# A change to a kernel

A Trainium2 kernel in Tile. Each change is traced through the code before it is run; then its result is given, and at the end why.

## The inputs

From the reference program:

~~~python
kernel_name = 'mk_conv_preact_d4_conv_nhwc128_e787d1'
~~~

The reference program's inputs, by name, type and shape:

~~~text
x: float32 [2, 128, 128, 128]
L0_conv_Wq: float32 [128, 128]
L0_conv_bq: float32 [128]
L0_conv_Wk: float32 [128, 128]
L0_conv_bk: float32 [128]
L0_conv_Wv: float32 [128, 128]
L0_conv_bv: float32 [128]
L0_conv_Wp: float32 [128, 128]
L0_conv_bp: float32 [128]
L0_conv_bias_table: float32 [2209, 4]
L1_conv_w1: float32 [128, 128, 16, 2]
L1_conv_w2: float32 [128, 128, 16, 2]
L1_conv_ff_w0: float32 [128, 512]
L1_conv_ff_b0: float32 [512]
L1_conv_ff_w1: float32 [512, 128]
L1_conv_ff_b1: float32 [128]
L1_conv_ln_g: float32 [128]
L1_conv_ln_b: float32 [128]
L2_conv_Wf: float32 [128, 128]
L2_conv_bf: float32 [128]
L2_conv_Wi: float32 [128, 128]
L2_conv_bi: float32 [128]
L2_conv_Wd: float32 [128, 128]
L2_conv_bd: float32 [128]
L2_conv_A_real: float32 [64, 7, 7]
L2_conv_A_imag: float32 [64, 7, 7]
L2_conv_B_real: float32 [64, 7, 7]
L2_conv_B_imag: float32 [64, 7, 7]
L3_conv_W_in: float32 [512, 128]
L3_conv_conv_w: float32 [256, 1, 3, 3]
L3_conv_conv_b: float32 [256]
L3_conv_x_proj_w: float32 [4, 40, 256]
L3_conv_dt_proj_w: float32 [4, 256, 8]
L3_conv_dt_proj_b: float32 [4, 256]
L3_conv_A_logs: float32 [1024, 16]
L3_conv_Ds: float32 [1024]
L3_conv_ln_w: float32 [256]
L3_conv_ln_b: float32 [256]
L3_conv_W_out: float32 [128, 256]
~~~

## The kernel

This version passes the check below. Parts that the changes do not touch are left out, as marked.

~~~python
import math
from contextlib import ExitStack, contextmanager
import numpy as np
import concourse.bass as bass
import concourse.tile as tile
from concourse import mybir
F32 = mybir.dt.float32
AF = mybir.ActivationFunctionType
ALU = mybir.AluOpType
PSUM = bass.MemoryType.PSUM
DRAM = bass.MemoryType.DRAM
P = 128
NB = 2
C = 128
HW = 128
# ... lines 16 to 20 left out
class Consts:
    def __init__(self, ctx, tc, ins):
        nc = tc.nc
        pool = ctx.enter_context(tc.tile_pool(name="consts", bufs=1))
        self.ident = pool.tile([P, P], F32, name="ident")
        nc.sync.dma_start(self.ident, ins["c_ident"])
# ... lines 27 to 32 left out
def rsqrt_of(nc, out, in_, eps, mhalf):
    nc.gpsimd.tensor_scalar(out, in_, eps, None, ALU.add)
    nc.gpsimd.tensor_tensor(out, out, mhalf, ALU.pow)
def group_affine(tc, cs, small, psum, stats, scale, shift, tag, ps_tag="gn_ps"):
# ... lines 37 to 44 left out
    nc.vector.tensor_tensor(dev, mv[:, 0:1], mean, ALU.subtract)
    var = small.tile([P, 1], F32, name=f"gn_var_{tag}", tag="gn_var")
    nc.vector.scalar_tensor_tensor(var, dev, dev, mv[:, 1:2], ALU.mult, ALU.add)
# ... lines 48 to 52 left out
    nc.vector.tensor_scalar(shift, mean, scale, -1.0, ALU.mult, ALU.mult)
def halves_affine(tc, cs, small, psum, stats, scale, shift, tag):
# ... lines 55 to 59 left out
    nc.vector.tensor_tensor(low, cs.group[:, 0:half], cs.group[:, half:P], ALU.add)
    nc.vector.tensor_scalar(low, low, 0.5, None, ALU.mult)
# ... lines 62 to 65 left out
    def grouped(a, name):
        ps = psum.tile([P, 512], F32, name=f"hn_{name}_ps_{tag}", tag=f"hn_{name}_ps")
        nc.tensor.matmul(ps[:, 0:2], mat, a, start=True, stop=True)
        out = small.tile([P, 2], F32, name=f"hn_{name}_{tag}", tag=f"hn_{name}")
        nc.vector.tensor_copy(out, ps[:, 0:2])
# ... lines 71 to 78 left out
    nc.vector.tensor_tensor(dev, mv[:, :, 0], mean, ALU.subtract)
    nc.vector.tensor_tensor(dev, dev, dev, ALU.mult)
    nc.vector.tensor_tensor(dev, dev, mv[:, :, 1], ALU.add)
# ... lines 82 to 84 left out
    nc.vector.tensor_scalar(shift, mean, scale, -1.0, ALU.mult, ALU.mult)
# ... lines 86 to 104 left out
def layer0(tc, cs, ins, x, x1, stats1):
# ... lines 106 to 111 left out
    with ExitStack() as ctx:
# ... lines 113 to 115 left out
        two = pool("l0_two", 2)
        three = pool("l0_three", 3)
        ps_s = pool("l0_ps_s", 1, space=PSUM)
        ps_t = pool("l0_ps_t", 2, space=PSUM)
        ps_o = pool("l0_ps_o", 1, space=PSUM)
        ps_m = pool("l0_ps_m", 1, space=PSUM)
        wt = {}
        for k in ("q", "k", "v", "p"):
            wt[k] = w.tile([P, P], F32, name=f"w{k}T")
            nc.sync.dma_start(wt[k], ins[f"w{k}T"])
# ... lines 126 to 132 left out
        for h in range(NH):
            for r in range(4):
                for a in range(2):
# ... lines 136 to 140 left out
                    p0 = 96 - 32 * r
                    nc.scalar.dma_start(bias[p0 : p0 + 32, h, a], src)
# ... lines 143 to 146 left out
        rowps = ps_m.tile([P, 512], F32, name="rowps", tag="misc")
        nc.tensor.matmul(rowps[:, 0:P], bvx, wt["p"], start=True, stop=True)
        rowb = w.tile([P, P], F32, name="rowb")
        nc.vector.tensor_tensor(rowb, rowps[:, 0:P], bprow, ALU.add)
        def turned(a):
            return a.rearrange("p (a q) -> p a q", q=P)[:, :, ::-1]
# ... lines 153 to 160 left out
        def stats_group(b, blk, g, ps, tag):
            xl = stats[b, blk]
            tps = ps.tile([P, 4, P], F32, name=f"xt_{b}_{blk}_{g}", tag=tag)
            for j in range(4):
                nc.tensor.transpose(tps[:, j, :], xl[:, 4 * g + j, :], cs.ident)
            nc.vector.bn_stats(stats[b][:, blk * 2 + g, :], tps.rearrange("p a b -> p (a b)"))
        def normalise(b):
            sc = one.tile([P, 1], F32, name=f"sc0_{b}", tag=f"sc0_{b}")
            sh = one.tile([P, 1], F32, name=f"sh0_{b}", tag=f"sh0_{b}")
            group_affine(tc, cs, two, ps_m, stats[b], sc, sh, f"l0_{b}", "misc")
# ... lines 171 to 181 left out
        def strip_group(b, k, half, g, ps, tag):
            xl, flip = xs_[b, k, half]
            sc, sh = affine[b]
            tps = ps.tile([P, 4, P], F32, name=f"xq_{b}_{k}_{half}_{g}", tag=tag)
            for j in range(4):
                r = 4 * g + j
                nc.tensor.transpose(tps[:, j, :], xl[:, 7 - r if flip else r, :], cs.ident)
            r = 8 * half + 4 * g
            for n in range(2):
                src = tps.rearrange("p r (c n w) -> p c r n w", n=2, w=HS)[:, :, :, n]
                dst = xs_[b, k][:, n : n + NW, r : r + 4, HS * (1 - n) : HS * (2 - n)]
                nc.vector.tensor_scalar(dst, src, sc, sh, ALU.mult, ALU.add)
# ... lines 194 to 199 left out
        def keys(b, k, j):
# ... lines 201 to 203 left out
            kps = ps_m.tile([P, 512], F32, name=f"kps_{b}_{k}_{j}", tag="misc")
# ... lines 205 to 208 left out
            nc.vector.tensor_scalar(
                kc[b, k].rearrange("p a r c -> p (a r c)")[:, cols], kps[:, 0:384],
                bcol["k"], None, ALU.add,
            )
        def strip_now(b, k):
            for half in range(2):
                strip_load(b, k, half)
                for g in range(2):
                    strip_group(b, k, half, g, ps_t, "tps")
# ... lines 218 to 220 left out
        def values(b, k, j):
# ... lines 222 to 225 left out
            vps = ps_m.tile([P, 512], F32, name=f"vps_{b}_{k}_{j}", tag="misc")
# ... lines 227 to 231 left out
            (nc.scalar.copy if j % 2 else nc.vector.tensor_copy)(
# ... lines 233 to 235 left out
        held = {}
        def residual(m):
            b, wh, ww = wins[m]
            r0, c0 = wh * WS, ww * WS
            v = held.setdefault(m, {})
# ... lines 241 to 245 left out
            nc.gpsimd.tensor_tensor(
                xres, xres, rowb.unsqueeze(1).to_broadcast([P, 2, C]), ALU.add
            )
            v["xres"] = xres
        def queries(m):
            b, wh, ww = wins[m]
            v = held.setdefault(m, {})
            qps = ps_m.tile([P, 512], F32, name=f"qps_{m}", tag="misc")
# ... lines 254 to 264 left out
            nc.vector.tensor_scalar(
                turned(qT), qps[:, 0:256].rearrange("p (a q) -> p a q", q=P),
                bcol["q"], qscale, ALU.add, ALU.mult,
            )
            v["qT"] = qT
        def scores(u, g):
# ... lines 271 to 274 left out
            for h in range(NH):
# ... lines 276 to 281 left out
                v["sps", qt, g].append(sps)
        def biased(u, g, h):
# ... lines 284 to 292 left out
            nc.vector.tensor_tensor_reduce(
                blocks(v["s", qt][:, h, 512 * g : 512 * g + 512]), blocks(v["sps", qt, g][h]),
                bias[:, h, :, r0 : r0 + WS, :].rearrange("p a r c -> p a (r c)"),
                op0=ALU.add, op1=ALU.min, scale=-1.0, scalar=3.0e38,
# ... lines 297 to 308 left out
        def turn(u, c):
            m, qt = divmod(u, 2)
            h, g = divmod(c, 2)
            v = held[m]
            if c == 0:
                v["pT", qt] = two.tile([P, NH, 8, P], F32, name=f"pT_{u}", tag="pT")
            tps = ps_t.tile([P, 4, P], F32, name=f"tps_{u}_{c}", tag="tps")
            for j in range(4):
                k0 = (4 * g + j) * P
                nc.tensor.transpose(tps[:, j, :], v["s", qt][:, h, k0 : k0 + P], cs.ident)
            dst = v["pT", qt][:, h, 4 * g : 4 * g + 4, :]
            if g == 0 and h < 3:
                nc.vector.tensor_copy(dst, tps)
            else:
                nc.scalar.copy(dst, tps)
# ... lines 324 to 349 left out
        def spread(m):
            v = held[m]
            rps = ps_m.tile([P, 512], F32, name=f"rps_{m}", tag="misc")
            for qt in range(2):
                nc.tensor.transpose(
                    rps[:, qt * P : (qt + 1) * P], v["recx"][:, qt, :], cs.ident
                )
            rT = two.tile([P, 256], F32, name=f"rT_{m}", tag="rT")
            nc.scalar.copy(rT, rps[:, 0:256])
            v["rT"] = rT
        def weighted(m):
            v = held[m]
            aT = two.tile([P, 256], F32, name=f"aT_{m}", tag="aT")
            nc.vector.tensor_tensor(
                turned(aT), v["ops"].rearrange("p (a q) -> p a q", q=P),
                v["rT"].rearrange("p (a q) -> p a q", q=P), ALU.mult,
            )
            v["aT"] = aT
        def project(m):
# ... lines 369 to 371 left out
            pps = ps_m.tile([P, 512], F32, name=f"pps_{m}", tag="misc")
# ... lines 373 to 378 left out
            nc.vector.tensor_tensor(
                xo, pps[:, 0:256].rearrange("p (a c) -> p a c", c=C), v["xres"], ALU.add
# ... lines 381 to 386 left out
        def measure(m):
            b, wh, ww = wins[m]
            v = held.pop(m)
            xps = ps_m.tile([P, 512], F32, name=f"xps_{m}", tag="misc")
            for qt in range(2):
                nc.tensor.transpose(xps[:, qt * P : (qt + 1) * P], v["xo"][:, qt, :], cs.ident)
            nc.vector.bn_stats(stats1[b][:, wh * NW + ww, :], xps[:, 0:256])
        def background(u):
# ... lines 395 to 398 left out
            if k <= NW:
                if t in (0, 2):
                    strip_load(b, k, t // 2)
                if 1 <= t <= 4:
                    strip_group(b, k, (t - 1) // 2, (t - 1) % 2, ps_m, "misc")
# ... lines 404 to 407 left out
            if b + 1 < NB:
                if k <= NW:
# ... lines 410 to 413 left out
                    if 12 <= t:
                        j = t - 12
                        stats_group(b + 1, 2 * wh + j // 2, j % 2, ps_m, "misc")
                else:
# ... lines 418 to 421 left out
                    if 1 <= t <= 4:
                        stats_group(b + 1, 14 + (t - 1) // 2, (t - 1) % 2, ps_m, "misc")
# ... lines 424 to 427 left out
                    if 7 <= t <= 10:
                        strip_group(b + 1, 0, (t - 7) // 2, (t - 7) % 2, ps_m, "misc")
# ... lines 430 to 440 left out
        slots = 2 * len(wins)
        with in_order(tc):
            for blk in range(16):
                stats_load(0, blk)
                for g in range(2):
                    stats_group(0, blk, g, ps_t, "tps")
# ... lines 447 to 454 left out
            for u in range(-1, slots + 3):
                m, qt = divmod(u, 2)
                live = 0 <= u < slots
                ahead = 0 <= u + 1 < slots
# ... lines 459 to 475 left out
                for i in range(4):
                    if ahead:
                        biased(u + 1, 0, i)
                    if live:
                        turn(u, i)
# ... lines 481 to 484 left out
                if live:
                    turn(u, 4)
                if ahead:
                    scores(u + 1, 1)
                for i in range(4):
                    if ahead:
                        biased(u + 1, 1, i)
                    if live and i < 3:
                        turn(u, 5 + i)
# ... lines 494 to 498 left out
                if second:
                    spread(m)
# ... lines 501 to 511 left out
def layer1(tc, cs, ins, x1, x2, stats1, stats2):
    nc = tc.nc
    NM, NCOMP, HID = 16, 32, 512
    with ExitStack() as ctx:
# ... lines 516 to 524 left out
        for d in range(2):
            t = w.tile([P, 4096], F32, name=f"wsp{d}")
            nc.scalar.dma_start(t, ins[f"L1_conv_w{d + 1}"].rearrange("i o k r -> i (o k r)"))
            wsp.append(t.rearrange("i (o k r) -> i o k r", k=NM, r=2))
# ... lines 529 to 540 left out
        with tc.tile_pool(name="l1_gn_ps", bufs=1, space=PSUM) as gps:
# ... lines 542 to 544 left out
        nc.vector.tensor_scalar(sh0, sh, math.sqrt(HW), None, ALU.mult)
        for b in range(NB):
            gts = []
            with tc.tile_pool(name=f"l1_x_{b}", bufs=3) as xpool, \
                 tc.tile_pool(name=f"l1_f_{b}", bufs=2) as fpool, \
                 tc.tile_pool(name=f"l1_psa_{b}", bufs=2, space=PSUM) as psa:
                for d in range(2):
                    f = fpool.tile([P, 48, HW], F32, name=f"f_{b}_{d}", tag="f")
                    for blk in range(8):
                        n0 = blk * 16
                        xl = xpool.tile([P, 16, C], F32, name=f"xd_{b}_{d}_{blk}", tag="xd")
# ... lines 556 to 570 left out
                    nc.vector.tensor_scalar(f[:, 0, :], f[:, 0, :], sh0[:, b : b + 1], None, ALU.add)
# ... lines 572 to 584 left out
                    for g in range(8):
                        tps = psa.tile([P, 4, P], F32, name=f"gtp_{b}_{d}_{g}", tag="gtps")
                        for j in range(4):
                            n0 = 4 * (4 * g + j)
                            nc.tensor.transpose(
                                tps[:, j, :], gm[:, n0 : n0 + 4, :].rearrange("o n k -> o (n k)"), cs.ident
                            )
                        if g % 2:
                            nc.vector.tensor_copy(gt[:, 4 * g : 4 * g + 4, :], tps)
                        else:
                            nc.scalar.copy(gt[:, 4 * g : 4 * g + 4, :], tps)
                    gts.append(gt)
            with tc.tile_pool(name=f"l1_acc_{b}", bufs=1) as accp, \
                 tc.tile_pool(name=f"l1_m_{b}", bufs=2) as mp, \
                 tc.tile_pool(name=f"l1_psb_{b}", bufs=2, space=PSUM) as psb, \
                 tc.tile_pool(name=f"l1_psc_{b}", bufs=1, space=PSUM) as psc:
                acc = accp.tile([P, HW, HW], F32, name=f"acc_{b}")
                for d in (1, 0):
                    for g in range(32):
# ... lines 604 to 607 left out
                        if d == 1:
                            nc.scalar.copy(
                                acc[:, :, 4 * g : 4 * g + 4].rearrange("o h w -> o w h"), ips
                            )
                        else:
                            part = acc[:, 4 * g : 4 * g + 4, :]
                            nc.vector.tensor_tensor(part, part, ips, ALU.add)
                for tb in range(32):
# ... lines 616 to 633 left out
                    nc.vector.tensor_tensor(h2, ops, wide(rows["ff_b1"]), ALU.add)
# ... lines 635 to 641 left out
                    for r in range(4):
                        nc.vector.tensor_scalar(
                            h2[:, r, :], h2[:, r, :], mv[:, r, 0:1], rstd[:, r : r + 1],
                            ALU.subtract, ALU.mult,
                        )
                    nc.gpsimd.tensor_tensor(xr, xr, wide(rows["ln_b"]), ALU.add)
                    nc.vector.tensor_tensor(h2, h2, wide(rows["ln_g"]), ALU.mult)
                    xo = mp.tile([P, 4, C], F32, name=f"xo1_{t}", tag="xo1")
                    nc.vector.tensor_tensor(xo, h2, xr, ALU.add)
                    xps = psc.tile([P, 4, P], F32, name=f"xps1_{t}", tag="xps1")
                    for r in range(4):
                        nc.tensor.transpose(xps[:, r, :], xo[:, r, :], cs.ident)
# ... lines 654 to 656 left out
                    nc.scalar.copy(xT, xps)
                    nc.sync.dma_start(x2[b, :, 512 * tb : 512 * tb + 512], xT)
def layer2(tc, cs, ins, x2, x3, stats2, stats3):
    nc = tc.nc
    HC = C // 2
    N = 512
    STEPS = HW * HW // (2 * N)
    with ExitStack() as ctx:
# ... lines 665 to 667 left out
        two = pool("l2_two", 2)
# ... lines 669 to 671 left out
        for j, k in enumerate("fid"):
            nc.scalar.dma_start(wcat[:, j, :], ins[f"L2_conv_W{k}"])
            h = ins[f"L2_conv_b{k}"]
            for p0 in (0, HC):
                nc.scalar.dma_start(
                    bcol[p0 : p0 + HC, j, :], bass.AP(h.tensor, h.offset, [[1, HC], [HC, 2]])
# ... lines 678 to 683 left out
        nc.vector.tensor_scalar(minus, cs.ident, -1.0, None, ALU.mult)
        ker = w.tile([P, 2, 2, HC], F32, name="ker")
        nc.gpsimd.memset(ker, 0.0)
        for j, k in enumerate("AB"):
# ... lines 688 to 693 left out
            nc.vector.tensor_scalar(ker[64:113, j, 1, :], ker[64:113, j, 1, :], -1.0, None, ALU.mult)
# ... lines 695 to 697 left out
        with tc.tile_pool(name="l2_gn_ps", bufs=1, space=PSUM) as gps:
            for b in range(NB):
# ... lines 700 to 703 left out
                for r in range(2):
                    cols = slice(r * HC, (r + 1) * HC)
                    for p0 in (0, HC):
                        nc.tensor.matmul(
                            aps[p0 : p0 + HC, r, :], cs.ident[:, cols], st, start=True, stop=True
                        )
                        for j in range(3):
                            nc.tensor.matmul(
                                bps[p0 : p0 + HC, j, r : r + 1], wcat[:, j, cols], st[:, 1:2],
# ... lines 713 to 715 left out
                nc.vector.tensor_tensor(bias[:, b], bcol, bps, ALU.add)
                nc.vector.tensor_scalar(bias[:, b, 0], bias[:, b, 0], 2.0, None, ALU.add)
                nc.vector.tensor_scalar(wg[:, b], wcat, st[:, 0:1], None, ALU.mult)
        ps_g = pool("l2_ps_g", 2, space=PSUM)
        ps_a = pool("l2_ps_a", 1, space=PSUM)
        ps_s = pool("l2_ps_s", 1, space=PSUM)
        halves = ((0, 0), (HC, 1))
        held = {}
# ... lines 724 to 730 left out
        def tile_of(i, name, shape, pl=one, tag=None):
            held.setdefault(i, {})[name] = t = pl.tile(shape, F32, name=f"{name}_{i}", tag=tag or f"l2{name}")
            return t
        D, W, H = [P, 2, NB, N], [P, NB, N], [P, N]
        def load(i):
            xT = tile_of(i, "xT", [P, NB, 2 * N], two)
            p0 = 2 * N * i
            for b in range(NB):
                nc.sync.dma_start(xT[:, b, :], x2[b, :, p0 : p0 + 2 * N])
            tab = tile_of(i, "tab", [P, 2 * N])
            nc.sync.dma_start(tab, ins["c_fft"][:, p0 : p0 + 2 * N])
        def load_halves(i):
            xh = tile_of(i, "xh", D, three)
            for q, h in halves:
                p0 = 2 * N * i + N * h
                for r in range(2):
                    nc.sync.dma_start(
                        xh[q : q + HC, r],
                        x2[:, r * HC : (r + 1) * HC, p0 : p0 + N].rearrange("b c n -> c b n"),
                    )
        def store(i):
            xh = held[i]["xh"]
            for q, h in halves:
                p0 = 2 * N * i + N * h
                for r in range(2):
                    nc.sync.dma_start(
                        x3[:, r * HC : (r + 1) * HC, p0 : p0 + N].rearrange("b c n -> c b n"),
                        xh[q : q + HC, r],
                    )
        def kernels(i, j, name):
            ps = tile_of(i, name, [P, 2, N], ps_a, "l2aps")
            for r in range(2):
                for q, h in halves:
                    nc.tensor.matmul(
                        ps[q : q + HC, r, :], ker[:, j, r, :], held[i]["tab"][:, h * N : (h + 1) * N],
                        start=True, stop=True,
                    )
            return ps
        def gate(i, j, r):
            ps = tile_of(i, f"g{j}{r}", W, ps_g, "l2gps")
            for b in range(NB):
                for q, h in halves:
                    nc.tensor.matmul(
                        ps[q : q + HC, b, :], wg[:, b, j, r * HC : (r + 1) * HC],
# ... lines 775 to 779 left out
        def front(i):
            h = lambda n: held[i][n]
            def a1():
                ps = kernels(i, 0, "aps")
                A.activation(tile_of(i, "sq", [P, 2, N]), ps, AF.Square)
            def a2():
                V.tensor_tensor(tile_of(i, "mag", H), h("sq")[:, 0], h("sq")[:, 1], ALU.add)
            def a3():
                A.activation(h("mag"), h("mag"), AF.Sqrt, bias=eps_col)
            def a4():
                V.tensor_scalar(tile_of(i, "rec", H), h("mag"), 1e-8, None, ALU.add)
# ... lines 791 to 794 left out
            def a7():
                V.scalar_tensor_tensor(h("rec"), h("mag"), 0.95, h("rec"), ALU.mult, ALU.mult)
            def a8():
                V.tensor_tensor(tile_of(i, "ar", [P, 2, N], two), h("aps"), over(h("rec"), 2), ALU.mult)
            def a9():
                A.activation(tile_of(i, "sq", [P, 2, N]), h("ar"), AF.Square)
            def a10():
                V.tensor_tensor(tile_of(i, "al", H, two), h("sq")[:, 0], h("sq")[:, 1], ALU.add)
                kernels(i, 1, "bps")
            def a11():
                A.copy(tile_of(i, "br", [P, 2, N]), h("bps"))
# ... lines 806 to 813 left out
            def d1(r):
                if r == 0:
                    tile_of(i, "e", D)
                gated(i, 2, r, h("e"), AF.Abs)
# ... lines 818 to 825 left out
            def d4(r):
                if r == 0:
                    tile_of(i, "up", D)
                A.activation(h("up")[:, r], h("e")[:, r], AF.Identity, bias=one_col)
            def d5(r):
                if r == 0:
                    tile_of(i, "ln", D)
                A.activation(h("ln")[:, r], h("up")[:, r], AF.Ln)
            def c5():
                V.scalar_tensor_tensor(h("e"), h("up"), -1.0, h("e"), ALU.add, ALU.subtract)
            def d6(r):
                ps = tile_of(i, f"sp{r}", W, ps_s, "l2sps")
                for b in range(NB):
                    nc.tensor.matmul(ps[:, b], cs.ident, h("s")[:, r, b], start=True, stop=False)
                    nc.tensor.matmul(ps[:, b], cs.ident, h("ln")[:, r, b], start=False, stop=False)
                    nc.tensor.matmul(ps[:, b], minus, h("e")[:, r, b], start=False, stop=True)
            def d7(r):
                V.scalar_tensor_tensor(h("ig")[:, r], h(f"sp{r}"), 0.1, h("ig")[:, r], ALU.mult, ALU.mult)
# ... lines 844 to 851 left out
            def v1():
                V.tensor_tensor(tile_of(i, "v", D, two), h("xn"), both(h("br")[:, 0]), ALU.mult)
            def v2():
                V.tensor_tensor(h("xn"), h("xn"), both(h("br")[:, 1]), ALU.mult)
            def v3():
                V.tensor_tensor(h("v")[:, 0], h("v")[:, 0], h("xn")[:, 1], ALU.subtract)
            def v4():
                V.tensor_tensor(h("v")[:, 1], h("v")[:, 1], h("xn")[:, 0], ALU.add)
            def v5():
                V.tensor_tensor(h("v"), h("v"), h("ig"), ALU.mult)
# ... lines 862 to 869 left out
        def back(i):
# ... lines 871 to 878 left out
            M, AD, SU = ALU.mult, ALU.add, ALU.subtract
            def last(r):
                ps = tile_of(i, f"xs{r}", W, ps_s, "l2sps")
                for n in range(NB):
                    nc.tensor.matmul(ps[:, n], cs.ident, v["xh"][:, r, n], start=True, stop=False)
                    nc.tensor.matmul(ps[:, n], cs.ident, v["hv"][:, r, n], start=False, stop=False)
                    nc.tensor.matmul(ps[:, n], cs.ident, v["m1"][:, r, n], start=False, stop=True)
                A.copy(v["xh"][:, r], ps)
            def measure(r):
                for n in range(NB):
                    V.bn_stats(stats3[n][:, r * STEPS + i, :], v[f"xs{r}"][:, n])
                if r == 1:
                    store(i)
# ... lines 892 to 951 left out
def layer3_conv(tc, cs, ins, x3, xs, xst, sc, sh):
# ... lines 953 to 955 left out
    with ExitStack() as ctx:
        pool = lambda name, bufs, **kw: ctx.enter_context(tc.tile_pool(name=name, bufs=bufs, **kw))
        w = pool("l3a_w", 1)
        two = pool("l3a_two", 2)
        three = pool("l3a_three", 3)
        ps_t = pool("l3a_ps_t", 2, space=PSUM)
        ps_z = pool("l3a_ps_z", 2, space=PSUM)
        ps_c = pool("l3a_ps_c", 2, space=PSUM)
# ... lines 964 to 971 left out
        nc.vector.tensor_tensor(
            cw, cw, win.unsqueeze(1).to_broadcast([P, most, 256]), ALU.mult
        )
        for b in range(NB):
            for hg in range(4):
# ... lines 977 to 985 left out
                while r < end:
# ... lines 987 to 991 left out
                    p0 = r - 32 * hg + 1
                    nc.scalar.activation(
                        xpad[:, p0 : p0 + n, 1:129], xl[:, 0:n, :], AF.Identity,
# ... lines 995 to 998 left out
                for e in range(2):
# ... lines 1000 to 1004 left out
                    for r in range(0, 34, 4):
# ... lines 1006 to 1011 left out
                        nc.scalar.copy(xz[:, r : r + n, 1:129], zps[:, 0:n, :])
                    xwe = three.tile([P, 4, 32, 32], F32, name=f"xw_{t}", tag="xw")
                    xw.append(xwe)
                    for g in range(4):
# ... lines 1016 to 1026 left out
                        for tap in range(MATS[e], TAPS):
                            dy, dx = tap // 3, tap % 3
                            r = 8 * g + dy
                            nc.vector.scalar_tensor_tensor(
                                acc, xz[:, r : r + 8, dx : dx + HW], cv[:, tap, e : e + 1],
                                cps if tap == MATS[e] else acc, ALU.mult, ALU.add,
                            )
                        nc.scalar.activation(
                            xwe[:, :, 8 * g : 8 * g + 8, :].rearrange("p g r w -> p r g w"),
                            acc.rearrange("p r (g w) -> p r g w", w=32),
                            AF.Silu, bias=cb[:, e : e + 1],
                        )
                for wg in range(4):
                    t = f"{b}_{hg}_{wg}"
                    xv = two.tile([P, 2, 32, 32], F32, name=f"xv_{t}", tag="xv")
                    for e in range(2):
                        nc.scalar.copy(xv[:, e], xw[e][:, wg].rearrange("p h w -> p w h"))
                        nc.sync.dma_start(
                            xs[0, b, hg, wg, :, e, :], xw[e][:, wg].rearrange("p h w -> p (h w)")
                        )
                        nc.sync.dma_start(
                            xs[1, b, hg, wg, :, e, :], xv[:, e].rearrange("p w h -> p (w h)")
                        )
                    xt = two.tile([P, 8, 256], F32, name=f"xt_{t}", tag="xt")
                    for g in range(4):
                        tps = ps_t.tile([P, 2, 2, P], F32, name=f"xtps_{t}_{g}", tag="x3t")
                        for j in range(2):
                            for e in range(2):
                                h0 = 4 * (2 * g + j)
                                nc.tensor.transpose(
                                    tps[:, j, e, :],
                                    xw[e][:, wg, h0 : h0 + 4, :].rearrange("p h w -> p (h w)"),
                                    cs.ident,
                                )
                        nc.scalar.copy(
                            xt[:, 2 * g : 2 * g + 2, :], tps.rearrange("p j e d -> p j (e d)")
                        )
                    nc.sync.dma_start(xst[b, hg, wg].rearrange("(t p) d -> p t d", p=P), xt)
def layer3_scan(tc, cs, ins, xs, xst, yc, ys):
    nc = tc.nc
    NS, DR, NX, T = 16, 8, 40, 512
    with ExitStack() as ctx:
        pool = lambda name, bufs, **kw: ctx.enter_context(tc.tile_pool(name=name, bufs=bufs, **kw))
        w = pool("l3b_w", 1)
        one = pool("l3b_one", 1)
        two = pool("l3b_two", 2)
        three = pool("l3b_three", 3)
        four = pool("l3b_four", 4)
# ... lines 1075 to 1081 stand in the diff
        )
        sel = w.tile([P, 32], F32, name="sel")
        nc.sync.dma_start(sel, ins["c_sel32"])
        xpw = w.tile([P, 4, 2, NX], F32, name="xpw")
        for k in range(4):
            nc.sync.dma_start(xpw[:, k], ins["x_projT"][k].rearrange("(e p) c -> p e c", p=P))
        dtw = w.tile([65, 4, 256], F32, name="dtw")
        nc.sync.dma_start(dtw, ins["dt_ext"])
        xds = []
        for i in range(2):
            t = w.tile([65, T], F32, name=f"xd{i}")
            nc.gpsimd.memset(t, 0.0)
            nc.gpsimd.memset(t[64:65, :], 1.0)
            xds.append(t)
        dsk = w.tile([P, 2, 2, 2], F32, name="dsk")
        nc.sync.dma_start(dsk.rearrange("p a b c -> p (a b c)"), cols_of(ins["L3_conv_Ds"], 1024))
        nc.vector.tensor_tensor(dsk[:, 0], dsk[:, 0], dsk[:, 1], ALU.add)
        na = w.tile([P, 4, 32], F32, name="na")
        nc.sync.dma_start(na, ins["A_logs_t"])
        nc.scalar.activation(na, na, AF.Exp)
        nc.vector.tensor_scalar(na, na, -1.0, None, ALU.mult)
        parts = [
            (b, order + 2 * back, s, sub)
            for b in range(NB)
            for order in range(2)
            for back in range(2)
            for s in (range(15, -1, -1) if back else range(16))
            for sub in ((1, 0) if back else (0, 1))
        ]
        zero = w.tile([P, NB, 4, 32], F32, name="states")
        nc.gpsimd.memset(zero, 0.0)
        states = {(b, k): zero[:, b, k] for b in range(NB) for k in range(4)}
        held = {}
        def tag_of(i):
            return "_".join(map(str, parts[i]))
        def place(i):
            b, k, s, sub = parts[i]
            return b, (s % 4, s // 4) if k % 2 else (s // 4, s % 4)
        def load_x(i):
            b, k, s, sub = parts[i]
            _, (hg, wg) = place(i)
            xc = four.tile([P, 2, T], F32, name=f"xc_{tag_of(i)}", tag="xc")
            nc.sync.dma_start(xc, xs[k % 2, b, hg, wg, :, :, sub * T : sub * T + T])
            held[i] = {"xc": xc}
        def load_u(i):
            b, k, s, sub = parts[i]
            _, (hg, wg) = place(i)
            ut = one.tile([P, 4, 256], F32, name=f"ut_{tag_of(i)}", tag="ut")
            px = xst[b, hg, wg]
            if k % 2:
                cols = px.rearrange("(h t w) d -> w h t d", h=32, w=4)
                for w4 in range(4):
                    nc.sync.dma_start(
                        ut[32 * w4 : 32 * w4 + 32], cols[w4, :, 4 * sub : 4 * sub + 4, :]
                    )
            else:
                nc.sync.dma_start(
                    ut, px.rearrange("(t p) d -> p t d", p=P)[:, 4 * sub : 4 * sub + 4, :]
                )
            held[i]["ut"] = ut
        def project(e):
            def f(i):
                k = parts[i][1]
                v = held[i]
                if e == 0:
                    v["xps"] = ps_m.tile([P, T], F32, name=f"xdps_{tag_of(i)}", tag="misc")
                nc.tensor.matmul(
                    v["xps"][0:NX, :], xpw[:, k, e, :], v["xc"][:, e, :],
                    start=(e == 0), stop=(e == 1),
                )
            return f
        def projected(i):
            v = held[i]
            xd = xds[i % 2]
            nc.scalar.copy(xd[0:NX, :], v["xps"][0:NX, :])
            v["cd"] = dr.tile([NS, T], F32, name=f"cd_{tag_of(i)}", tag="cd")
            nc.sync.dma_start(v["cd"], xd[DR + NS : NX, :])
            v["xd"] = xd
        def turn_b(i):
            v = held[i]
            v["bps"] = ps_m.tile([P, 4, NX], F32, name=f"btps_{tag_of(i)}", tag="misc")
            for j in range(4):
                nc.tensor.transpose(
                    v["bps"][:, j, :], v["xd"][0:NX, j * P : (j + 1) * P], cs.ident[0:NX, 0:NX]
                )
        def turned_b(i):
# ... lines 1168 to 1188 stand in the diff
            v = held[i]
            up = one.tile([P, 2, T], F32, name=f"up_{tag_of(i)}", tag="up")
            nc.vector.tensor_scalar(up, v["ae"], 1.0, None, ALU.add)
            v["up"] = up
        def softplus_c(i):
            v = held[i]
# ... lines 1195 to 1220 stand in the diff
            dd = dr.tile([2, P, T], F32, name=f"dd_{t}", tag="dd")
            nc.sync.dma_start(dd.rearrange("e p t -> p e t"), v["dl"])
            db = two.tile([P, 8, T], F32, name=f"db_{t}", tag="db")
            for n in range(4):
                src = bass.AP(dd.tensor, dd.offset, [[T, 32], [32 * T, 8], [1, T]])
                nc.sync.dma_start(db[32 * n : 32 * n + 32], src)
            cb = two.tile([P, 4, T], F32, name=f"cb_{t}", tag="cb")
            cd = v["cd"]
            for n in range(4):
                src = bass.AP(cd.tensor, cd.offset + n * T, [[0, 32], [4 * T, 4], [1, T]])
                nc.sync.dma_start(cb[32 * n : 32 * n + 32], src)
            v["db"], v["cb"] = db, cb
# ... lines 1233 to 1255 stand in the diff
                yf = one.tile([P, 2, T], F32, name=f"yf_{tag_of(i)}", tag="yf")
                nc.sync.dma_start(yf, yc[b, k - 2, s, sub])
                held[i]["yf"] = yf
        def skip(e):
            def f(i):
                k = parts[i][1]
                v = held[i]
                if e == 0:
                    v["ysb"] = one.tile([P, 2, T], F32, name=f"ysb_{tag_of(i)}", tag="ysb")
                ysb, yps = v["ysb"], v["yps"]
                if k < 2:
                    nc.vector.scalar_tensor_tensor(
                        ysb[:, e, :], v["xc"][:, e, :], dsk[:, 0, k, e : e + 1], yps[e],
                        ALU.mult, ALU.add,
                    )
                else:
                    nc.vector.tensor_tensor(ysb[:, e, :], v["yf"][:, e, :], yps[e], ALU.add)
            return f
        def pixels_of(i):
            b, k, s, sub = parts[i]
            i0 = 8 * s + 4 * sub
            if k % 2 == 0:
                return ys[b, 0].rearrange("(i j) d -> j i d", j=P)[:, i0 : i0 + 4, :]
            return ys[b, 1].rearrange("(j i) d -> j i d", i=P)[:, i0 : i0 + 4, :]
        def unturn(g):
            def f(i):
                b, k, s, sub = parts[i]
                if k < 2:
                    if g == 0:
# ... lines 1285 to 1319 stand in the diff
                i, rest = divmod(g - r, 8)
                if where == place and rest == 0 and 0 <= i < len(parts):
                    step(i)
        def exponentials(g):
            i, s = divmod(g, 8)
            q, e = divmod(s, 2)
            k = parts[i][1]
            da = three.tile([P, 4, T], F32, name=f"da_{tag_of(i)}_{s}", tag="da")
            for j in range(4):
                c = 8 * q + 4 * e + j
                nc.scalar.activation(
                    da[:, j, :], held[i]["db"][:, 4 * e + j, :], AF.Exp, scale=na[:, k, c : c + 1]
                )
            held[i][("da", s)] = da
        def products(g):
            i, s = divmod(g, 8)
            q, half = divmod(s, 2)
            v = held[i]
            but = five.tile([P, 2, 8, 4, 32], F32, name=f"but_{tag_of(i)}_{s}", tag="but")
            v[("but", q, half)] = but
            bt = v["bt"]
            du = v["du"].rearrange("p t (g c) -> p t g c", c=32)
            for j in range(2):
                tb = 2 * half + j
                for n in range(4):
                    c = DR + 4 * q + n
                    if n == 3 and (tb < 3 or q % 2):
                        nc.gpsimd.tensor_tensor(
                            but[:, j, :, n, :], du[:, tb],
                            bt[:, tb, c : c + 1].unsqueeze(2).to_broadcast([P, 8, 32]), ALU.mult,
                        )
                    else:
                        nc.scalar.activation(
                            but[:, j, :, n, :], du[:, tb], AF.Copy, scale=bt[:, tb, c : c + 1]
                        )
        def sums(g):
            i, s = divmod(g, 8)
            q, e = divmod(s, 2)
            v = held[i]
            if q == 0:
                v.setdefault("yps", {})[e] = ps_y.tile(
                    [P, T], F32, name=f"yps_{tag_of(i)}_{e}", tag=f"yps{e}"
# ... lines 1362 to 1366 left out
                    start=(q == 0), stop=(q == 3),
                )
        def tiles(g):
            i, s = divmod(g, 8)
            q, e = divmod(s, 2)
            b, k, _, _ = parts[i]
            rev = k >= 2
            v = held[i]
            state = states[(b, k)]
            da = v.pop(("da", s))
            hs = three.tile([P, 4, T], F32, name=f"hs_{tag_of(i)}_{s}", tag="hs")
            c0 = 8 * q + 4 * e
            for j in range(4):
                ups = ps_u.tile([P, T], F32, name=f"ups_{tag_of(i)}_{s}_{j}", tag="ups")
                for tb in range(4):
                    nc.tensor.transpose(
                        ups[:, tb * P : (tb + 1) * P],
                        v[("but", q, tb // 2)][:, tb % 2, 4 * e + j].rearrange("p n c -> p (n c)"),
                        cs.ident,
                    )
                o, a, u = hs[:, j, :], da[:, j, :], ups
                if rev:
                    o, a, u = o[:, ::-1], a[:, ::-1], u[:, ::-1]
                nc.vector.tensor_tensor_scan(
                    o, a, u, state[:, c0 + j : c0 + j + 1], ALU.mult, ALU.add
                )
                at(g, j)
            v[("hs", s)] = hs
        def kept(g):
            i, s = divmod(g, 8)
            b, k, _, _ = parts[i]
            hs = held[i][("hs", s)]
            last = hs[:, :, 0:1] if k >= 2 else hs[:, :, T - 1 : T]
            nc.scalar.copy(states[(b, k)][:, 4 * s : 4 * s + 4].unsqueeze(2), last)
        def weighted(g):
            i, s = divmod(g, 8)
            v = held[i]
            hs = v[("hs", s)]
            nc.gpsimd.tensor_tensor(
                hs, hs, v["cb"][:, s // 2, :].unsqueeze(1).to_broadcast([P, 4, T]), ALU.mult
# ... lines 1407 to 1413 stand in the diff
                if 0 <= g - 1 < slots:
                    kept(g - 1)
                at(g, "mid")
                if 0 <= g + 2 < slots:
                    products(g + 2)
                if 0 <= g - 1 < slots:
                    weighted(g - 1)
                if 0 <= g < slots:
                    tiles(g)
                else:
                    for j in range(4):
                        at(g, j)
                if 0 <= g - 2 < slots:
                    sums(g - 2)
                at(g, "end")
def layer3_out(tc, cs, ins, x3, ys, out, sc, sh):
    nc = tc.nc
    D = 256
    T = 4 * HW
    with ExitStack() as ctx:
        pool = lambda name, bufs, **kw: ctx.enter_context(tc.tile_pool(name=name, bufs=bufs, **kw))
        w = pool("l3c_w", 1)
        two = pool("l3c_two", 2)
        four = pool("l3c_four", 6)
        ps = pool("l3c_ps", 2, space=PSUM)
        wz = w.tile([P, D], F32, name="wz")
        nc.sync.dma_start(wz, ins["winT"][:, 256:512])
        wo = w.tile([P, 2, C], F32, name="wo")
        nc.sync.dma_start(wo, ins["woutT"].rearrange("(e p) c -> p e c", p=P))
        lnw = w.tile([P, 2], F32, name="lnw")
        nc.sync.dma_start(lnw, cols_of(ins["L3_conv_ln_w"], D))
        lnb = w.tile([P, 2], F32, name="lnb")
        nc.sync.dma_start(lnb, cols_of(ins["L3_conv_ln_b"], D))
        held = {}
        def load(m):
            b, it = divmod(m, 32)
            xl = four.tile([P, T], F32, name=f"xl3_{m}", tag="xl3")
            nc.sync.dma_start(xl, x3[b, :, T * it : T * it + T])
            ys2 = []
            for k in range(2):
# ... lines 1454 to 1457 left out
                ys2.append(y)
            held[m] = {"xl": xl, "y": ys2[0], "y2": ys2[1]}
        def join(m):
            v = held[m]
            nc.vector.tensor_tensor(v["y"], v["y"], v["y2"], ALU.add)
        def normal(m):
            v = held[m]
            b = m // 32
            v["xT"] = two.tile([P, T], F32, name=f"xT3_{m}", tag="xT3")
# ... lines 1467 to 1469 left out
        def gate(m):
            v = held[m]
            z = two.tile([P, 2, T], F32, name=f"z_{m}", tag="z")
            for e in range(2):
                zps = ps.tile([P, T], F32, name=f"zps_{m}_{e}", tag="zps")
# ... lines 1475 to 1479 left out
        def norm(m):
# ... lines 1481 to 1489 left out
            for r in range(4):
                nc.vector.tensor_scalar(
                    y[:, r, :], y[:, r, :], mv[:, r, 0:1], rstd[:, r : r + 1],
                    ALU.subtract, ALU.mult,
                )
        def weigh(m):
            v = held[m]
            yT = two.tile([P, 2, T], F32, name=f"yT_{m}", tag="yT")
            for e in range(2):
                yps = ps.tile([P, 4, P], F32, name=f"yTp_{m}_{e}", tag="yTp")
                for r in range(4):
                    nc.tensor.transpose(
                        yps[:, r, :], v["y"][:, r, e * P : (e + 1) * P], cs.ident
# ... lines 1503 to 1507 left out
            nc.vector.tensor_tensor(yT, yT, v["z"], ALU.mult)
            v["yT"] = yT
        def project(m):
            v = held.pop(m)
            b, it = divmod(m, 32)
            ops = ps.tile([P, 4, C], F32, name=f"ops3_{m}", tag="ops3")
            for r in range(4):
                px = slice(r * P, (r + 1) * P)
                nc.tensor.matmul(ops[:, r, :], v["xl"][:, px], cs.ident, start=True, stop=False)
# ... lines 1517 to 1521 left out
            nc.scalar.copy(xo, ops)
# ... lines 1523 to 1529 left out
def program(tc, ins, out):
    nc = tc.nc
    with ExitStack() as ctx:
        dram = ctx.enter_context(tc.tile_pool(name="scratch", bufs=1, space=DRAM))
        cs = Consts(ctx, tc, ins)
# ... lines 1535 to 1550 left out
        with tc.tile_pool(name="l3_gn", bufs=2) as small, \
             tc.tile_pool(name="l3_gn_ps", bufs=1, space=PSUM) as gps:
# ... lines 1553 to 1557 left out
def constants():
# ... lines 1559 to 1564 left out
    two = np.where(k == 0, 1.0, 2.0)
    idft = np.concatenate([(co * two).T, (-si * np.where(k == 0, 0.0, 2.0)).T], axis=0)
# ... lines 1567 to 1590 left out
def laid_out(inputs):
    a = {n: np.asarray(inputs[n]) for n in _RAW}
    g = lambda n: np.asarray(inputs[n])
    for k in "qkvp":
        a[f"w{k}T"] = g(f"L0_conv_W{k}").T
    tab = g("L0_conv_bias_table")
    a["table_rev"] = np.concatenate([tab[-8:], tab[:1841]], axis=0)[::-1].T
    for k in "AB":
        for r in ("real", "imag"):
            a[f"ker_{k}_{r}"] = g(f"L2_conv_{k}_{r}").reshape(64, 49).T
    a["winT"] = g("L3_conv_W_in").T
    a["conv_w_t"] = g("L3_conv_conv_w").reshape(256, 9).T
# ... lines 1603 to 1609 left out
    a["woutT"] = g("L3_conv_W_out").T
# ... lines 1611 to 1627 left out
~~~

## The check

Each version is built for the chip and then run in the instruction-level simulator with its race detector on. The run must end, and the outputs must be finite and agree with the reference within bounds. A version can fail by a data race, a semaphore race, a deadlock, NaN or inf, wrong values, a read of memory that it has not written, or a refusal by the build. The simulator fills memory that was never written with NaN and refuses most reads of bytes that still belong to an earlier tile. Tile gives a tile its slot at its first write; tiles of one tag take their slots in the order in which the code first writes them, while other ready work may be reordered; a deadlock over slots is found when the kernel is built.

## Change 1, to the kernel above

~~~diff
--- before.py
+++ after.py
@@ -1075,7 +1075,7 @@
         five = pool("l3b_five", 5)
         ps_u = pool("l3b_ps_u", 3, space=PSUM)
         ps_y = pool("l3b_ps_y", 1, space=PSUM)
-        ps_m = pool("l3b_ps_m", 3, space=PSUM)
+        ps_m = pool("l3b_ps_m", 1, space=PSUM)
         dr = pool("l3b_dr", 3, space=DRAM)
         tc.keep_in_program_order(
             nc.scalar.preload_act_table_set("natural_log_exp_and_others")
@@ -1168,21 +1168,22 @@
             v = held[i]
             v["bt"] = two.tile([P, 4, NX], F32, name=f"bt_{tag_of(i)}", tag="bt")
             nc.vector.tensor_copy(v["bt"], v["bps"])
+        def two_banks(i, name):
+            return ps_m.tile([P, 2, T], F32, name=f"{name}_{tag_of(i)}", tag="pair")
         def ranks(e):
             def f(i):
                 k = parts[i][1]
                 v = held[i]
-                ps = ps_m.tile([P, T], F32, name=f"dtps_{tag_of(i)}_{e}", tag="misc")
+                if e == 0:
+                    v["dps"] = two_banks(i, "dtps")
                 nc.tensor.matmul(
-                    ps, dtw[:, k, e * P : (e + 1) * P], v["xd"], start=True, stop=True
-                )
-                v.setdefault("dps", []).append(ps)
+                    v["dps"][:, e], dtw[:, k, e * P : (e + 1) * P], v["xd"], start=True, stop=True
+                )
             return f
         def softplus_a(i):
             v = held[i]
             ae = one.tile([P, 2, T], F32, name=f"ae_{tag_of(i)}", tag="ae")
-            for e in range(2):
-                nc.scalar.activation(ae[:, e, :], v["dps"][e], AF.Abs)
+            nc.scalar.activation(ae, v["dps"], AF.Abs)
             nc.scalar.activation(ae, ae, AF.Exp, scale=-1.0)
             v["ae"] = ae
         def softplus_b(i):
@@ -1195,26 +1196,17 @@
             dl = one.tile([P, 2, T], F32, name=f"dl_{tag_of(i)}", tag="dl")
             nc.scalar.activation(dl, v["up"], AF.Ln)
             v["dl"] = dl
-        def softplus_d(e):
-            def f(i):
-                v = held[i]
-                ps = v["dps"][e]
-                nc.vector.scalar_tensor_tensor(ps, ps, 0.0, v["ae"][:, e, :], ALU.max, ALU.add)
-            return f
-        def softplus_e(e):
-            def f(i):
-                v = held[i]
-                ps = v["dps"][e]
-                nc.vector.scalar_tensor_tensor(
-                    ps, v["up"][:, e, :], -1.0, ps, ALU.add, ALU.subtract
-                )
-            return f
-        def softplus_f(e):
-            def f(i):
-                v = held[i]
-                dl = v["dl"][:, e, :]
-                nc.vector.tensor_tensor(dl, dl, v["dps"][e], ALU.subtract)
-            return f
+        def softplus_d(i):
+            v = held[i]
+            ps = v["dps"]
+            nc.vector.scalar_tensor_tensor(ps, ps, 0.0, v["ae"], ALU.max, ALU.add)
+        def softplus_e(i):
+            v = held[i]
+            ps = v["dps"]
+            nc.vector.scalar_tensor_tensor(ps, v["up"], -1.0, ps, ALU.add, ALU.subtract)
+        def softplus_f(i):
+            v = held[i]
+            nc.vector.tensor_tensor(v["dl"], v["dl"], v["dps"], ALU.subtract)
         def spread(i):
             v = held[i]
             t = tag_of(i)
@@ -1233,23 +1225,21 @@
         def turn(g):
             def f(i):
                 v = held[i]
-                tps = ps_m.tile([P, 2, 2, P], F32, name=f"dltps_{tag_of(i)}_{g}", tag="misc")
+                if g == 0:
+                    v["tps"] = two_banks(i, "dltps")
                 for j in range(2):
                     for e in range(2):
                         p0 = (2 * g + j) * P
-                        nc.tensor.transpose(tps[:, j, e, :], v["dl"][:, e, p0 : p0 + P], cs.ident)
-                v.setdefault("tps", []).append(tps)
+                        nc.tensor.transpose(
+                            v["tps"][:, g, 256 * j + P * e : 256 * j + P * e + P],
+                            v["dl"][:, e, p0 : p0 + P], cs.ident,
+                        )
             return f
-        def turned(g):
-            def f(i):
-                v = held[i]
-                if g == 0:
-                    v["du"] = two.tile([P, 4, 256], F32, name=f"du_{tag_of(i)}", tag="du")
-                nc.vector.tensor_tensor(
-                    v["du"][:, 2 * g : 2 * g + 2, :], v["ut"][:, 2 * g : 2 * g + 2, :],
-                    v["tps"][g].rearrange("p j e d -> p j (e d)"), ALU.mult,
-                )
-            return f
+        def turned(i):
+            v = held[i]
+            v["du"] = two.tile([P, 4, 256], F32, name=f"du_{tag_of(i)}", tag="du")
+            flat = lambda a: a.rearrange("p t d -> p (t d)")
+            nc.vector.tensor_tensor(flat(v["du"]), flat(v["ut"]), flat(v["tps"]), ALU.mult)
         def load_forth(i):
             b, k, s, sub = parts[i]
             if k >= 2:
@@ -1285,35 +1275,35 @@
                         nc.sync.dma_start(yc[b, k, s, sub], held.pop(i)["ysb"])
                     return
                 v = held[i]
-                tps = ps_m.tile([P, 2, 2, P], F32, name=f"ytps_{tag_of(i)}_{g}", tag="misc")
+                if g == 0:
+                    v["ytps"] = two_banks(i, "ytps")
                 for j in range(2):
                     for e in range(2):
                         p0 = (2 * g + j) * P
-                        nc.tensor.transpose(tps[:, j, e, :], v["ysb"][:, e, p0 : p0 + P], cs.ident)
-                v.setdefault("ytps", []).append(tps)
+                        nc.tensor.transpose(
+                            v["ytps"][:, g, 256 * j + P * e : 256 * j + P * e + P],
+                            v["ysb"][:, e, p0 : p0 + P], cs.ident,
+                        )
             return f
         def store(i):
             if parts[i][1] < 2:
                 return
             v = held.pop(i)
             yt = one.tile([P, 4, 256], F32, name=f"yt_{tag_of(i)}", tag="yt")
-            for g in range(2):
-                nc.scalar.copy(
-                    yt[:, 2 * g : 2 * g + 2, :], v["ytps"][g].rearrange("p j e d -> p j (e d)")
-                )
+            flat = lambda a: a.rearrange("p t d -> p (t d)")
+            nc.scalar.copy(flat(yt), flat(v["ytps"]))
             nc.sync.dma_start(pixels_of(i), yt)
         steps = [
             (-15, "end", load_x), (-10, "end", load_u),
             (-10, 1, project(0)), (-10, 2, project(1)), (-9, "head", projected),
             (-8, 0, turn_b), (-8, 1, ranks(0)), (-8, 2, ranks(1)),
             (-7, "head", softplus_a), (-7, 0, turned_b), (-7, 2, softplus_b),
-            (-6, "mid", softplus_c), (-6, 0, softplus_d(0)), (-6, 1, softplus_d(1)),
-            (-6, 2, softplus_e(0)), (-6, 3, softplus_e(1)),
-            (-5, 0, softplus_f(0)), (-5, 1, softplus_f(1)), (-5, 2, spread),
-            (-4, 0, turn(0)), (-4, 1, turn(1)), (-3, 0, turned(0)), (-3, 1, turned(1)),
+            (-6, "mid", softplus_c), (-6, 0, softplus_d), (-6, 2, softplus_e),
+            (-5, 0, softplus_f), (-5, 2, spread),
+            (-4, 0, turn(0)), (-4, 1, turn(1)), (-3, 0, turned),
             (6, "end", load_forth), (9, 3, skip(0)), (10, 3, skip(1)),
-            (13, 2, unturn(0)), (13, 3, unturn(1)),
-            (14, "head", store),
+            (14, 0, unturn(0)), (14, 1, unturn(1)),
+            (15, "head", store),
         ]
         def at(g, place):
             for r, where, step in steps:
@@ -1407,7 +1397,7 @@
             )
         slots = 8 * len(parts)
         with in_order(tc):
-            for g in range(-15, slots + 7):
+            for g in range(-15, slots + 8):
                 at(g, "head")
                 if 0 <= g + 1 < slots:
                     exponentials(g + 1)
~~~

### Trace

1. The hunks in order.
 - `ps_m` goes from `bufs=3` to `bufs=1`.
 - A helper `two_banks` makes `[P, 2, T]` tiles under the new tag "pair". `ranks(e)` writes half e of one such tile, and `softplus_a` reads it whole.
 - `softplus_d/e/f` become one instruction each over `[P, 2, T]`.
 - `turn(g)` writes half g of a "pair" tile, and `turned` becomes one multiply over flattened views.
 - `unturn(g)` writes half g of a "pair" tile, and `store` becomes one copy.
 - In the step table d, e, f and `turned` are merged, `unturn` moves from (13, 2/3) to (14, 0/1), and `store` from (14, head) to (15, head).
 - The driving loop ends at `slots + 8`.

2. PSUM space. T is 512 fp32, or 2 KiB, so a "pair" tile is 4096 B, exactly two banks. `ps_u` holds 3 slots of one bank. `ps_y` holds tags `yps0` and `yps1` at one bank each, 2 in all. `ps_m` now holds "misc" (1 bank) plus "pair" (2 banks). The sum is 3 + 2 + 1 + 2 = 8 banks, which is 16384 B per partition, and the old sum was 3 + 2 + 3 = 8. The pool is full but not over.

3. Can the single "misc" slot be requested while held? `at` runs a step for part i when `g - r == 8*i`, so only r modulo 8 matters.
 - `xps`: first written by `project(0)` at r = -10 (residue 6, place 1), last read by `projected` at r = -9 (residue 7, head).
 - `btps`: first written by `turn_b` at residue 0, place 0, last read by `turned_b` at residue 1, place 0.
 - The next `xps` starts at residue 6.

 With i = 0: g = -10 to -9, then g = -8 to -7; part 1 begins at g = -2. No lifetimes cross.

4. The same question for the single "pair" slot, which three users share.
 - `dtps`: residue 0, places 1 and 2; last access `softplus_f` at residue 3, place 0.
 - `dltps`: residue 4, places 0 and 1; last access `turned` at residue 5, place 0.
 - `ytps`: r = 14, residue 6, places 0 and 1; last access `store` at r = 15, residue 7, head.
 - The next `dtps` is at residue 0, place 1.

 A middle trip, with part 40 stored and part 42 prepared: g = 334 and 335 carry `ytps` of part 40. At g = 328, `dtps` of part 42 starts and ends at 331, and its `dltps` occupies 332 to 333. Each holder is finished in code order before the next first write, so no deadlock arises from written order. The old times (13, 2) would have been residue 5 with `store` at residue 6; the new ones sit after `turned` as well. `in_order(tc)` has its body left out, but the code order alone is already acyclic.

5. Is the extra trip enough? The last part has i = len-1, and its `store` needs g = 8*(len-1) + 15 = slots + 7. `range(-15, slots + 8)` ends at slots + 7, so it runs. In the added trip `kept`, `weighted`, `tiles`, `sums`, `products` and `exponentials` are all excluded by their bounds.

6. The suspicious move is the forward result. For k < 2, `unturn(0)` sends `held.pop(i)["ysb"]` to `yc[b, k, s, sub]`, now at g = 8i + 14. `load_forth` reads `yc[b, k - 2, s, sub]` at g = 8i + 6, place "end". Backward parts begin 32 after the forward ones and visit (s, sub) in reverse. The tightest pair is therefore part 31 (s = 15, sub = 1) and part 32. The write falls at 8*31 + 14 = 262, place 0, and the read at 8*32 + 6 = 262, place "end". Does the write come first in the code? In trip 262, `tiles(g)` calls `at(g, 0)` from its j loop, and `at(g, "end")` is the last line of the trip. The read comes after by half a trip, so the dependency tracker sees a write followed by a read and must wait for DMA completion. Part 33 reads part 30, written at 254. The pairs in the other orders and batches repeat these offsets.

7. Do other buffers outlive their slot after the delay? `ysb` (pool `one`) is first written by `skip(0)` at 8i + 9 and now last read at 8i + 14; the next first write is at 8i + 17. `yt` is written at 8i + 15 and again no earlier than 8i + 23. No `held[i]` lookup follows the pop at 14 for k < 2, since `store` returns before its own pop. For k >= 2 the pop happens at 15, after both `unturn` halves.

8. Softplus, one instruction at a time. `v["dps"]` is created at e = 0 in place 1, and both halves are filled by place 2; `softplus_a` reads at the next head, r = -7. `softplus_d` at (-6, 0) takes PSUM `ps` and SBUF `ae`; `softplus_e` at (-6, 2) takes SBUF `up` and PSUM `ps`; `softplus_f` takes SBUF `dl` and PSUM `dps`. Each has one PSUM tensor input, the limit that the Trainium skill's PSUM page gives for VectorE. Output dtype is fp32. In-place outputs match their inputs element for element. The value remains ln(up) - ((up-1) - (max(x,0) + ae)), as before. `dl` from `softplus_c` at (-6, mid) precedes f, and `spread` follows f.

9. Are two-bank operands legal on these engines? The Trainium skill's advanced details allow several PSUM banks to be read by one instruction, and its SBUF page records VectorE PSUM writes whose second block, one 2 KiB row further, lands in the next bank. The contiguous 1024 elements do exactly that. Each matmul or transpose still writes inside one bank: `[:, e]` is 512 columns, and the transposes take 128 columns from 256j + 128e, ending at 512 at most.

10. Flat layouts. A transpose for (g, j, e) lands at 512g + 256j + 128e. In `ut`, `du` and `yt`, t = 2g + j gives 256(2g + j) + 128e, the same offset. All 1024 columns are written over two calls before `turned` or `store`. `du` is ready at 8i - 3, place 0, and `products` first needs it at g = 8i - 2. `ut` is next loaded at 8i - 2, end, after `turned`. Since nothing accumulates, `start=True` bit clearing in each bank is harmless.

11. No fault was found. The riskiest access is the `yc` read at g = 262, closed by `at(g, "end")` standing after `tiles(g)`; next is the single "pair" slot, closed by the residues in step 4. The forecast is that the check is met, with small doubt left to the omitted `in_order` body.

Verdict before the run: it passes the check (chance of passing: 92 in 100).

### Result

The version passed the check. It also gave the right result on a Trainium2 chip.

## Why change 1 passed

A near version produced NaN or inf:

~~~text
NonfiniteError: ys_77 has 4096 nan elements, 3.125%
~~~

From that version to this one:

~~~diff
--- before.py
+++ after.py
@@ -1398,5 +1398,5 @@
         slots = 8 * len(parts)
         with in_order(tc):
-            for g in range(-15, slots + 7):
+            for g in range(-15, slots + 8):
                 at(g, "head")
                 if 0 <= g + 1 < slots:
~~~

The place most easily broken is the tail of the driving loop. The new table runs `(15, "head", store)`, and `at` fires a step only when `divmod(g - r, 8)` gives remainder 0 for a part in range. `parts` has 2 × 2 × 2 × 16 × 2 = 256 entries, so `slots` is 2048 and the last part needs g = 8 × 255 + 15 = 2055. `range(-15, slots + 8)` ends at 2055; the old `slots + 7` ended at 2054.

The near version differs only in that bound. Its last `store` never runs, so the copy into `yt` and the DMA to `pixels_of(i)` are missing. That part is b = 1, k = 3, s = 0, sub = 0, so `i0` is 0 and columns 0 to 3 of each of the 128 rows in `ys[b, 1]` stay unwritten. The check fills unwritten memory with NaN.

A later read of 512 pixels by 256 channels, 131072 elements, covers four rows. Four of 128 pixels in each are missing: 4 × 4 × 256 = 4096, or 3.125%, matching the message. The line that names `ys_77` is left out, so that it is such a load in `layer3_out` is likely, not certain.

The deciding rule comes from the code: the trip range must reach the largest step offset.

The trace in hindsight. The forecast was right. Step 5 decided it: it worked out that the last `store` needs slots + 7 and that the new range reaches it, which is what the near version lacks. The last step ranked the `yc` read and the single "pair" slot as riskiest, but both closings recount correctly: write and read in trip 262 with the write first, and residues that do not cross.

The pass settles, for this version, the doubt about the `in_order` body, which is left out. The two-bank operands of step 9 also gave right results on the chip.

To carry over. When a step of a software-pipelined loop is moved to a later offset, recompute the last trip that the final item needs and compare it with the loop's end. A store moved past the end leaves its part of the DRAM buffer unwritten.
